# Repacking the interaction features of a raw-Bass DLRM kernel from seven to six contraction tiles, with matching weight layout, copies and scratch placement

A Trainium2 kernel in raw Bass, reviewed for correctness before it was run.

## The reference

~~~python
import numpy as np
import jax
import jax.numpy as jnp
def _softmax(x, axis=-1):
    return jax.nn.softmax(x, axis=axis)
def _gelu(x):
    return jax.nn.gelu(x, approximate=True)
def _silu(x):
    return jax.nn.silu(x)
def _sigmoid(x):
    return jax.nn.sigmoid(x)
def _layernorm(x, axis=-1, eps=1e-05):
    m = jnp.mean(x, axis=axis, keepdims=True)
    v = jnp.var(x, axis=axis, keepdims=True)
    return (x - m) / jnp.sqrt(v + eps)
def _scatter_add(tgt, idx, src, axis=0):
    return tgt.at[idx].add(src)
def _segment_sum(src, seg, n):
    return jax.ops.segment_sum(src, seg, n)
kernel_name = 'mk_rec_standalone_d1_rec_r8_165e10'
def setup_inputs(seed: int=0):
    np.random.seed(seed)
    _w = jnp.asarray
    def _rec_inputs():
        import jax
        import jax.numpy as jnp
        _rk = jax.random.key(seed)
        r_dense_x = -0.00338568 + 1.0005 * jax.random.normal(jax.random.fold_in(_rk, 1), (2048, 13), jnp.float32)
        r_sparse_off = jax.random.randint(jax.random.fold_in(_rk, 2), (26, 2048), 0, 2048, jnp.int32)
        return (r_dense_x, r_sparse_off)
    r_dense_x, r_sparse_off = _rec_inputs()
    def _L0_rec_setup():
        import jax, jax.numpy as jnp
        import numpy as np
        NUM_SPARSE = 26
        EMB_ROWS = 12500
        D = 64
        B = 2048
        NUM_DENSE = 13
        NUM_FEA = NUM_SPARSE + 1
        def _emb_bag_sum(table, idx, off):
            seg = jnp.searchsorted(off, jnp.arange(idx.shape[0]), side='right') - 1
            return jax.ops.segment_sum(table[idx], seg, num_segments=off.shape[0])
        def _forward(dense_x, sparse_off, sparse_idx, emb_tables, W_bot0, b_bot0, W_bot1, b_bot1, W_bot2, b_bot2, W_top0, b_top0, W_top1, b_top1, W_top2, b_top2):
            x = jax.nn.relu(dense_x @ W_bot0 + b_bot0)
            x = jax.nn.relu(x @ W_bot1 + b_bot1)
            x = jax.nn.relu(x @ W_bot2 + b_bot2)
            pooled = jax.vmap(_emb_bag_sum)(emb_tables, sparse_idx, sparse_off)
            T = jnp.concatenate([x[:, None, :], jnp.transpose(pooled, (1, 0, 2))], axis=1)
            Z = jnp.einsum('bik,bjk->bij', T, T)
            li, lj = np.triu_indices(NUM_FEA, k=1)
            z = jnp.concatenate([x, Z[:, li, lj]], axis=1)
            y = jax.nn.relu(z @ W_top0 + b_top0)
            y = jax.nn.relu(y @ W_top1 + b_top1)
            y = y @ W_top2 + b_top2
            return jax.nn.sigmoid(y[:, 0])
        key = jax.random.key(seed)
        ks = jax.random.split(key, 12)
        inp = {}
        inp['dense_x'] = jax.random.normal(ks[0], (B, NUM_DENSE), dtype=jnp.float32)
        inp['sparse_off'] = jnp.tile(jnp.arange(B, dtype=jnp.int64)[None, :], (NUM_SPARSE, 1))
        inp['sparse_idx'] = jax.random.randint(ks[1], (NUM_SPARSE, B), 0, EMB_ROWS, dtype=jnp.int64)
        inp['emb_tables'] = jax.random.uniform(ks[2], (NUM_SPARSE, EMB_ROWS, D), dtype=jnp.float32, minval=-0.01, maxval=0.01)
        def lin(k, fan_in, fan_out):
            lim = (6.0 / (fan_in + fan_out)) ** 0.5
            return jax.random.uniform(k, (fan_in, fan_out), dtype=jnp.float32, minval=-lim, maxval=lim)
        inp['W_bot0'] = lin(ks[3], NUM_DENSE, 512)
        inp['b_bot0'] = jnp.zeros((512,), jnp.float32)
        inp['W_bot1'] = lin(ks[4], 512, 256)
        inp['b_bot1'] = jnp.zeros((256,), jnp.float32)
        inp['W_bot2'] = lin(ks[5], 256, D)
        inp['b_bot2'] = jnp.zeros((D,), jnp.float32)
        inter = NUM_FEA * (NUM_FEA - 1) // 2 + D
        inp['W_top0'] = lin(ks[6], inter, 512)
        inp['b_top0'] = jnp.zeros((512,), jnp.float32)
        inp['W_top1'] = lin(ks[7], 512, 256)
        inp['b_top1'] = jnp.zeros((256,), jnp.float32)
        inp['W_top2'] = lin(ks[8], 256, 1)
        inp['b_top2'] = jnp.zeros((1,), jnp.float32)
        return inp
    _L0_rec_all = _L0_rec_setup()
    _L0_rec_in = {k: v for k, v in _L0_rec_all.items() if k in ('sparse_idx', 'emb_tables', 'W_bot0', 'b_bot0', 'W_bot1', 'b_bot1', 'W_bot2', 'b_bot2', 'W_top0', 'b_top0', 'W_top1', 'b_top1', 'W_top2', 'b_top2')}
    del _L0_rec_all
    return {'r_dense_x': r_dense_x, 'r_sparse_off': r_sparse_off, 'L0_rec_sparse_idx': _L0_rec_in['sparse_idx'], 'L0_rec_emb_tables': _L0_rec_in['emb_tables'], 'L0_rec_W_bot0': _L0_rec_in['W_bot0'], 'L0_rec_b_bot0': _L0_rec_in['b_bot0'], 'L0_rec_W_bot1': _L0_rec_in['W_bot1'], 'L0_rec_b_bot1': _L0_rec_in['b_bot1'], 'L0_rec_W_bot2': _L0_rec_in['W_bot2'], 'L0_rec_b_bot2': _L0_rec_in['b_bot2'], 'L0_rec_W_top0': _L0_rec_in['W_top0'], 'L0_rec_b_top0': _L0_rec_in['b_top0'], 'L0_rec_W_top1': _L0_rec_in['W_top1'], 'L0_rec_b_top1': _L0_rec_in['b_top1'], 'L0_rec_W_top2': _L0_rec_in['W_top2'], 'L0_rec_b_top2': _L0_rec_in['b_top2']}
def reference(r_dense_x, r_sparse_off, L0_rec_sparse_idx, L0_rec_emb_tables, L0_rec_W_bot0, L0_rec_b_bot0, L0_rec_W_bot1, L0_rec_b_bot1, L0_rec_W_bot2, L0_rec_b_bot2, L0_rec_W_top0, L0_rec_b_top0, L0_rec_W_top1, L0_rec_b_top1, L0_rec_W_top2, L0_rec_b_top2):
    import jax
    import jax.numpy as jnp
    def _L0_rec_ref(dense_x, sparse_off, sparse_idx, emb_tables, W_bot0, b_bot0, W_bot1, b_bot1, W_bot2, b_bot2, W_top0, b_top0, W_top1, b_top1, W_top2, b_top2):
        import jax, jax.numpy as jnp
        import numpy as np
        NUM_SPARSE = 26
        EMB_ROWS = 12500
        D = 64
        B = 2048
        NUM_DENSE = 13
        NUM_FEA = NUM_SPARSE + 1
        def _emb_bag_sum(table, idx, off):
            seg = jnp.searchsorted(off, jnp.arange(idx.shape[0]), side='right') - 1
            return jax.ops.segment_sum(table[idx], seg, num_segments=off.shape[0])
        def _forward(dense_x, sparse_off, sparse_idx, emb_tables, W_bot0, b_bot0, W_bot1, b_bot1, W_bot2, b_bot2, W_top0, b_top0, W_top1, b_top1, W_top2, b_top2):
            x = jax.nn.relu(dense_x @ W_bot0 + b_bot0)
            x = jax.nn.relu(x @ W_bot1 + b_bot1)
            x = jax.nn.relu(x @ W_bot2 + b_bot2)
            pooled = jax.vmap(_emb_bag_sum)(emb_tables, sparse_idx, sparse_off)
            T = jnp.concatenate([x[:, None, :], jnp.transpose(pooled, (1, 0, 2))], axis=1)
            Z = jnp.einsum('bik,bjk->bij', T, T)
            li, lj = np.triu_indices(NUM_FEA, k=1)
            z = jnp.concatenate([x, Z[:, li, lj]], axis=1)
            y = jax.nn.relu(z @ W_top0 + b_top0)
            y = jax.nn.relu(y @ W_top1 + b_top1)
            y = y @ W_top2 + b_top2
            return jax.nn.sigmoid(y[:, 0])
        return _forward(dense_x, sparse_off, sparse_idx, emb_tables, W_bot0, b_bot0, W_bot1, b_bot1, W_bot2, b_bot2, W_top0, b_top0, W_top1, b_top1, W_top2, b_top2)
    y = _L0_rec_ref(r_dense_x, r_sparse_off, L0_rec_sparse_idx, L0_rec_emb_tables, L0_rec_W_bot0, L0_rec_b_bot0, L0_rec_W_bot1, L0_rec_b_bot1, L0_rec_W_bot2, L0_rec_b_bot2, L0_rec_W_top0, L0_rec_b_top0, L0_rec_W_top1, L0_rec_b_top1, L0_rec_W_top2, L0_rec_b_top2)
    return y
_drawn_inputs = setup_inputs
def setup_inputs(seed=0):
    import zlib
    import numpy as np
    out = dict(_drawn_inputs(seed))
    spreads = {'L0_rec_b_bot0': (0.0, 0.8),
     'L0_rec_b_bot1': (0.0, 0.8),
     'L0_rec_b_bot2': (0.0, 2.0),
     'L0_rec_b_top0': (0.0, 0.467),
     'L0_rec_b_top1': (0.0, 0.8)}
    factors = {'r_dense_x': 6.814,
     'L0_rec_emb_tables': 8.0,
     'L0_rec_W_bot0': 6.688,
     'L0_rec_W_bot1': 5.025,
     'L0_rec_W_bot2': 5.611,
     'L0_rec_W_top2': 3.123}
    for name, (base, spread) in spreads.items():
        noise = np.random.default_rng([zlib.crc32(name.encode()), seed]).standard_normal(out[name].shape)
        drawn = base * np.exp(spread * noise) if base else spread * noise
        out[name] = jnp.asarray(drawn.astype(out[name].dtype))
    for name, factor in factors.items():
        out[name] = (out[name] * factor).astype(out[name].dtype)
    return out
~~~

## The kernel before

This version passed the check below.

~~~python
from contextlib import ExitStack
import concourse.bass as bass
from concourse import mybir
F32 = mybir.dt.float32
BF16 = mybir.dt.bfloat16
F16 = mybir.dt.float16
I32 = mybir.dt.int32
ALU = mybir.AluOpType
ACT = mybir.ActivationFunctionType
AX = mybir.AxisListType
P = 128
T = 26
FEA = T + 1
ROWS = 12500
D = 64
B = 2048
NB = B // P
HALF = B // 2
STEPS = 2 * NB - 1
DENSE, H0, H1 = 13, 512, 256
Y0, Y1 = 512, 256
CH = 256
NCH = B // CH
HCH = CH // 2
QUAD = 4
NJ = (T + QUAD - 1) // QUAD
FPAD = 32
SUB = 4
UNITS = HCH // (SUB * QUAD)
GB = 2 * SUB * QUAD
BANK = 512
BEATS = 8
ROWS_LEFT = NB + NB // 2 - 1
LAG = NB - 2
def build(nc, off, idx, tables, xT, Wb0, bb0, Wb1, bb1, Wb2, bb2, Wt0, bt0, Wt1, bt1, Wt2, bt2, out):
    with ExitStack() as ctx:
        def sb(name, shape, dt=F32):
            return ctx.enter_context(nc.sbuf_tensor(name, shape, dt))
        def sem(name):
            return ctx.enter_context(nc.semaphore(name))
        featT = sb("featT", [P, FEA * HALF])
        wt0 = sb("wt0", [P, NJ, Y0])
        z = sb("z", [P, 2, NJ, 2, HCH])
        x_sb = sb("x_sb", [DENSE, B])
        still = sb("still", [P, 2, GB, FPAD])
        moving = sb("moving", [P, 2, GB // QUAD, 2, QUAD, T])
        NR = NB * D
        loop = sb("loop", [P, 2 * NR + 16 * P + NR])
        ge_lo = sb("ge_lo", [P, NB, P], BF16)
        eq_hi = sb("eq_hi", [P, NB, NB], BF16)
        lt_hi = sb("lt_hi", [P, NB, NB], BF16)
        lo_all = sb("lo_all", [P, (T + 1) * NB], F16)
        hi_all = sb("hi_all", [P, (T + 1) * NB], F16)
        lo_slot = sb("lo_slot", [P, NB])
        idx_all = sb("idx_all", [P, (T + 2) * NB], I32)
        idx_slot = sb("idx_slot", [P, 2, NB], I32)
        seg = sb("seg", [P, 2, NB])
        k_row = sb("k_row", [1, T * 32], I32)
        ident = sb("ident", [P, P])
        iota_l = sb("iota_l", [P, P], BF16)
        ones = sb("ones", [P, P], BF16)
        zeros = sb("zeros", [P, P], BF16)
        iota_h = sb("iota_h", [P, NB])
        bag_base = sb("bag_base", [P, NB])
        wt2 = sb("wt2", [P, Y1 // P])
        bias = sb("bias", [P, 16])
        cb0, cb1, cb2, ct0, ct1, ct2 = 0, 4, 6, 7, 11, 13
        def parts(tile, *widths):
            at, found = 0, []
            for w in widths:
                found.append(tile[:, at:at + w])
                at += w
            return found
        rows, member, pooled = parts(loop, 2 * NR, 16 * P, NR)
        rows = rows.rearrange("p (a r) -> p a r", a=2)
        member = member.rearrange("p (s b) -> p s b", b=P)
        top0, top1, wt1, y_out = parts(loop, Y0 // P * CH, Y1 // P * CH, Y0 // P * Y1, 2 * CH)
        top0 = top0.rearrange("p (m c) -> p m c", c=CH)
        top1 = top1.rearrange("p (m c) -> p m c", c=CH)
        wt1 = wt1.rearrange("p (k n) -> p k n", n=Y1)
        early = z[:, :, :, :, :].rearrange("p s n h b -> p (s n h b)")
        wb0, wb1, wb2, hid0, hid1 = parts(early, H0, H0 // P * H1, H1 // P * D, H0 // P * CH, H1 // P * CH)
        wb1 = wb1.rearrange("p (k n) -> p k n", n=H1)
        wb2 = wb2.rearrange("p (k n) -> p k n", n=D)
        hid0 = hid0.rearrange("p (m c) -> p m c", c=CH)
        hid1 = hid1.rearrange("p (m c) -> p m c", c=CH)
        wb0 = wb0[0:DENSE, :]
        late = featT[:, (FEA - 8) * HALF:]
        TN = T * NB
        PW = STEPS + LAG
        (thr_raw, thr_i, lo_i, hi_i, idx_raw, idx_base, passed, block_end, k_of_step, k_int, off0, thr) = parts(
            late, B, TN, TN, TN, TN, TN, (NB - 1) * PW, NB, 32, 32, 1, B + 1)
        thr_raw, thr_i, lo_i, hi_i, idx_raw, idx_base, k_int = (
            x.bitcast(I32) for x in (thr_raw, thr_i, lo_i, hi_i, idx_raw, idx_base, k_int))
        thr_raw, passed, k_of_step, k_int, off0, thr = (x[0:T, :] for x in (thr_raw, passed, k_of_step, k_int, off0, thr))
        ps = ctx.enter_context(nc.psum_tensor("ps", [P, 8 * BANK], F32))
        def bank(n, k=1):
            return ps[:, n * BANK:(n + k) * BANK]
        COUNTS = bank(3)[:, 0:NB]
        ACC = (0, 4)
        off_in, idx_in, w_in, x_in = sem("off_in"), sem("idx_in"), sem("w_in"), sem("x_in")
        top_in = sem("top_in")
        consts_ready = sem("consts_ready")
        pool_step = sem("pool_step")
        dve_step = sem("dve_step")
        idx_ready = sem("idx_ready")
        thr_ready = sem("thr_ready")
        thr_turned = sem("thr_turned")
        digit_ready = sem("digit_ready")
        hot_ready = sem("hot_ready")
        counts_ready = sem("counts_ready")
        seg_ready = sem("seg_ready")
        kint_ready = sem("kint_ready")
        krow_in = sem("krow_in")
        slot_ready = sem("slot_ready")
        rows_in = [[sem(f"rows_in_{par}{h}") for h in "ab"] for par in ("even_", "odd_")]
        member_ready = sem("member_ready")
        member_used = sem("member_used")
        acc_read = sem("acc_read")
        turned = sem("turned")
        turned_read = sem("turned_read")
        mlp_made = sem("mlp_made")
        mlp_read = sem("mlp_read")
        staged_dve = sem("staged_dve")
        staged_act = sem("staged_act")
        gram_made = sem("gram_made")
        gram_act = sem("gram_act")
        gram_dve = sem("gram_dve")
        x_placed = sem("x_placed")
        top_made = sem("top_made")
        top_read = sem("top_read")
        out_done = [sem("out_done_a"), sem("out_done_b")]
        pool_held, dve_held, pe_held = sem("pool_held"), sem("dve_held"), sem("pe_held")
        block = ctx.enter_context(nc.Block())
        def stair_registers(engine_type, t):
            _, ks = nc.values_load_multi_w_load_instructions(
                k_row[0:1, bass.ds(t * 32, STEPS)], engines=(engine_type,), min_val=0, max_val=NB - 1,
                skip_runtime_bounds_check_because="k is a count of at most 15 blocks")
            return [nc.s_assert_within(k, max(0, s - NB + 1), min(NB - 1, s),
                                       skip_runtime_bounds_check_because="the staircase stays within the blocks")
                    for s, k in enumerate(ks)]
        def beat_steps(u):
            return range(4 * u, min(4 * u + 4, STEPS))
        def copy_unit(eng, copy, cs, done, unit):
            eng.wait_ge(gram_made, unit + 5)
            slot, par, col = (unit // UNITS) % 2, unit % 2, unit % UNITS * SUB * QUAD
            for c in cs:
                for m in range(QUAD):
                    n = len(range(1 + m, FEA, QUAD))
                    first = c * T + m
                    src = ps[32 * c:32 * c + 32, (4 + 2 * par) * BANK:(6 + 2 * par) * BANK].rearrange(
                        "p (g h j) -> p h g j", h=2, g=SUB)[:, :, :, first:first + (n - 1) * QUAD + 1:QUAD]
                    dst = z[32 * m:32 * m + 32, slot, 0:n, :, col + c:col + SUB * QUAD:QUAD]
                    last = copy(dst.rearrange("p n h g -> p h g n"), src)
            last.then_inc(done, 1)
        def features(first, half=None):
            rows_of = slice(0, P) if half is None else slice(D * half, D * half + D)
            return featT[rows_of, first * HALF:].rearrange("p (f b) -> p b f", b=HALF)
        def stage_moving(copy, batch, half):
            bags = features(1, half)[:, batch * GB:(batch + 1) * GB]
            return copy(moving[D * half:D * half + D, batch % 2, :, half],
                        bags.rearrange("p (g b) f -> p g b f", b=QUAD))
        def gram_unit(unit):
            pe = nc.tensor
            if unit % 2 == 0:
                pe.wait_ge(staged_dve, unit // 2 + 1)
                pe.wait_ge(staged_act, unit // 2 + 1)
            pe.wait_ge(gram_act, unit + 1)
            pe.wait_ge(gram_dve, unit + 1)
            slot = unit // 2 % 2
            for g in range(SUB):
                group = SUB * (unit % 2) + g
                at = (4 + 2 * (unit % 2)) * BANK + 2 * P * g
                last = pe.matmul(ps[:, at:at + 2 * P].rearrange("p (h j) -> p h j", h=2)[:, :, 0:QUAD * T],
                                 still[:, slot, QUAD * group:QUAD * (group + 1)].rearrange("p b f -> p (b f)"),
                                 moving[:, slot, group].rearrange("p h b f -> p h (b f)"), start=True, stop=True)
            last.then_inc(gram_made, 1)
        MLP_FROM = T // 2 - 1 - NCH
        MLP_TILES = (0, 1, 2, 3), (4, 5, 6)
        @block.sync
        def _(sp):
            sp.dma_start(idx_raw, idx).then_inc(idx_in, 16)
            sp.dma_start(thr_raw, off).then_inc(off_in, 16)
            sp.dma_start(x_sb[:, :], xT).then_inc(x_in, 16)
            sp.dma_start(wb0, Wb0).then_inc(x_in, 16)
            sp.dma_start(wb1, Wb1.rearrange("(k p) n -> p k n", p=P)).then_inc(x_in, 16)
            sp.dma_start(wb2, Wb2.rearrange("(k p) n -> p k n", p=P)).then_inc(x_in, 16)
            for col, vec, n, w in ((cb0, bb0, H0, P), (cb1, bb1, H1, P), (cb2, bb2, D, D),
                                   (ct0, bt0, Y0, P), (ct1, bt1, Y1, P), (ct2, bt2, 1, 1)):
                sp.dma_start(bias[0:w, col:col + n // w], vec).then_inc(w_in, 16)
            sp.dma_start(wt2[:, :], Wt2).then_inc(w_in, 16)
            sp.dma_start(wt0[:, :, :], Wt0).then_inc(w_in, 16)
            sp.wait_ge(kint_ready, 1)
            sp.dma_start(k_row[0:1, :].rearrange("a (t s) -> a t s", t=T), k_int).then_inc(krow_in, 16)
            sp.wait_ge(turned_read, T + 2)
            sp.dma_start(wt1, Wt1.rearrange("(k p) n -> p k n", p=P)).then_inc(top_in, 16)
            answer = out.rearrange("a (h c b) -> a c h b", h=2, c=NCH)
            for c in range(NCH):
                sp.wait_ge(top_read, 7 * (c + 1))
                sp.dma_start(answer[:, c], y_out[0:1, (c % 2) * CH:(c % 2 + 1) * CH].rearrange(
                    "a (h b) -> a h b", h=2)).then_inc(out_done[c % 2], 16)
            sp.wait_ge(out_done[0], 16 * NCH // 2)
            sp.wait_ge(out_done[1], 16 * NCH // 2)
        W_IN = 8 * 16
        @block.gpsimd
        def _(pool):
            g = nc.gpsimd
            small = dict(channel_multiplier=0, allow_small_or_imprecise_dtypes=True)
            g.iota(idx_base, [[ROWS, T], [0, NB]], base=0, channel_multiplier=0).then_inc(consts_ready, 1)
            g.memset(ident[:, :], 0.0).then_inc(pool_step, 1)
            pool.wait_ge(pool_step, 1)
            g.affine_select(out=ident[:, :], in_=ident[:, :], compare_op=ALU.not_equal, fill=1.0, base=0,
                            pattern=[[-1, P]], channel_multiplier=1).then_inc(consts_ready, 1)
            g.iota(block_end, [[P, NB]], base=P, **small).then_inc(consts_ready, 1)
            g.iota(iota_l[:, :], [[1, P]], base=0, **small).then_inc(consts_ready, 1)
            g.iota(iota_h[:, :], [[1, NB]], base=0, **small).then_inc(consts_ready, 1)
            g.iota(bag_base[:, :], [[P, NB]], base=0, **small).then_inc(consts_ready, 1)
            g.memset(ones[:, :], 1.0).then_inc(consts_ready, 1)
            g.memset(zeros[:, :], 0.0).then_inc(consts_ready, 1)
            table_rows = tables.rearrange("t r d -> (t r) d")
            with pool.Fori(0, T // 2) as it:
                for par in range(2):
                    for h in range(2):
                        pool.wait_ge(slot_ready, 4 * it + 2 * par + h + 1)
                        pool.sem_inc(pool_held, 1)
                        for k in range(h * NB // 2, (h + 1) * NB // 2):
                            g.indirect_dma_start(
                                rows[:, par, k * D:(k + 1) * D], None, table_rows,
                                bass.IndirectOffsetOnAxis(ap=idx_slot[:, par, k:k + 1], axis=0),
                            ).then_inc(rows_in[par][h], 16)
        CONSTS = 8
        @block.vector
        def _(dve):
            v = nc.vector
            chain = [0]
            def link(ins):
                chain[0] += 1
                ins.then_inc(dve_step, 1)
                dve.wait_ge(dve_step, chain[0])
            dve.wait_ge(idx_in, 16)
            dve.wait_ge(consts_ready, 1)
            v.memset(idx_all[:, TN:], 0)
            v.tensor_tensor(idx_all[:, 0:TN], idx_raw, idx_base, ALU.add).then_inc(idx_ready, 1)
            v.memset(pooled, 0.0).then_inc(acc_read, 1)
            dve.wait_ge(off_in, 16)
            v.memset(lo_all[:, TN:], 0.0)
            v.memset(hi_all[:, TN:], 0.0)
            v.memset(thr[:, 0:1], 0.0)
            v.memset(thr[:, B:B + 1], float(B))
            v.tensor_copy(off0, thr_raw[:, 0:1])
            link(v.tensor_copy(thr[:, 1:B], thr_raw[:, 1:B]))
            s = B // 2
            while s:
                n = B // (2 * s)
                mid = thr[:, s:s + (n - 1) * 2 * s + 1:2 * s]
                left = thr[:, 0:(n - 1) * 2 * s + 1:2 * s]
                right = thr[:, 2 * s:2 * s + (n - 1) * 2 * s + 1:2 * s]
                link(v.tensor_tensor(mid, mid, left, ALU.max))
                link(v.tensor_tensor(mid, mid, right, ALU.min))
                s //= 2
            link(v.tensor_scalar(off0, off0, 0.0, None, ALU.max))
            v.tensor_tensor(thr[:, 0:1], off0, thr[:, 1:2], ALU.min).then_inc(thr_ready, 1)
            dve.wait_ge(consts_ready, CONSTS)
            table = passed.rearrange("p (k j) -> p k j", k=NB - 1)
            v.memset(table[:, :, 0:LAG + 1], 0.0)
            v.memset(table[:, :, LAG + NB:], 1.0)
            starts = thr[:, P:B:P].rearrange("p (k j) -> p k j", k=1).broadcast_to([T, NB - 1, NB - 1])
            ends = block_end[0:T, 0:NB - 1].rearrange("p (k j) -> p k j", j=1).broadcast_to([T, NB - 1, NB - 1])
            link(v.tensor_tensor(table[:, :, LAG + 1:LAG + NB], starts, ends, ALU.is_ge))
            diagonal = passed[:, LAG:LAG + (NB - 1) * (PW - 1)].rearrange("p (k s) -> p s k", k=NB - 1)
            v.memset(k_int, 0)
            link(v.tensor_reduce(k_of_step[:, 0:STEPS], diagonal[:, 0:STEPS, :], AX.X, ALU.add))
            v.tensor_copy(k_int[:, 0:STEPS], k_of_step[:, 0:STEPS]).then_inc(kint_ready, 1)
            dve.wait_ge(thr_turned, 1)
            link(v.tensor_copy(thr_i.rearrange("p (t c) -> p c t", t=T),
                               bank(0)[:, 0:TN].rearrange("p (c t) -> p c t", t=T)))
            link(v.tensor_scalar(lo_i, thr_i, P - 1, None, ALU.bitwise_and))
            link(v.tensor_scalar(hi_i, thr_i, 7, None, ALU.arith_shift_right))
            link(v.tensor_copy(lo_all[:, 0:TN], lo_i))
            link(v.tensor_copy(hi_all[:, 0:TN], hi_i))
            def digits(t):
                hi = hi_all[:, bass.ds(t * NB, NB)].rearrange("p (c h) -> p c h", h=1).broadcast_to([P, NB, NB])
                io = iota_h[:, :].rearrange("p (c h) -> p c h", c=1).broadcast_to([P, NB, NB])
                v.tensor_tensor(eq_hi[:, :, :], hi, io, ALU.is_equal)
                v.tensor_tensor(lt_hi[:, :, :], hi, io, ALU.is_lt)
                v.tensor_copy(lo_slot[:, :], lo_all[:, bass.ds(t * NB, NB)]).then_inc(digit_ready, 1)
                dve.wait_ge(digit_ready, t + 1)
                dve.sem_inc(dve_held, 1)
            def low_digit(c):
                return v.tensor_scalar(ge_lo[:, c, :], iota_l[:, :], lo_slot[:, c:c + 1], None, ALU.is_ge)
            def find_seg(par, t):
                dve.wait_ge(counts_ready, t + 1)
                v.tensor_scalar(seg[:, par, :], COUNTS, -1.0, None, ALU.add).then_inc(seg_ready, 1)
            digits(0)
            for c in range(NB):
                last = low_digit(c)
            last.then_inc(hot_ready, 1)
            find_seg(0, 0)
            def table_sums(par, t):
                ks = stair_registers(mybir.EngineType.DVE, t)
                dve.wait_ge(seg_ready, t + 1)
                dve.sem_inc(dve_held, 1)
                for u in range(BEATS):
                    s1 = beat_steps(u)[-1]
                    seen = STEPS * t + STEPS + (s1 - 16) + 1 if s1 >= 16 else STEPS * t + min(s1 + 16, STEPS - 1) + 1
                    dve.wait_ge(member_used, seen)
                    dve.sem_inc(dve_held, 1)
                    for s in beat_steps(u):
                        last = v.tensor_scalar(member[:, s % 16, :], iota_l[:, :], bag_base[:, bass.ds(ks[s] * -1 + s, 1)],
                                               seg[:, par, bass.ds(ks[s], 1)], ALU.add, ALU.is_equal)
                    last.then_inc(member_ready, 1)
                    if u == 0:
                        digits(t + 1)
                    for c in range(4 * u, min(4 * u + 4, NB)):
                        last = low_digit(c)
                    if u == 3:
                        last.then_inc(hot_ready, 1)
                find_seg(1 - par, t + 1)
            dve.wait_ge(krow_in, 16)
            with dve.Fori(0, T // 2) as it:
                for par in range(2):
                    table_sums(par, 2 * it + par)
            def stage(batch):
                dve.wait_ge(gram_made, 2 * batch + 2)
                v.tensor_copy(still[:, batch % 2, :, 0:FEA], features(0)[:, batch * GB:(batch + 1) * GB])
                stage_moving(v.tensor_copy, batch, 0).then_inc(staged_dve, 1)
            v.memset(still[:, :, :, FEA:], 0.0)
            v.memset(moving[0:D, :, :, 1], 0.0)
            v.memset(moving[D:P, :, :, 0], 0.0)
            dve.wait_ge(turned_read, T + 2)
            stage(0)
            for unit in range(NCH * UNITS):
                if unit % 2 == 0 and unit + 2 < NCH * UNITS:
                    stage(unit // 2 + 1)
                if unit % UNITS == 0 and unit >= 2 * UNITS:
                    dve.wait_ge(top_made, 7 * (unit // UNITS - 2) + 4)
                copy_unit(dve, v.tensor_copy, (3,), gram_dve, unit)
        @block.scalar
        def _(act):
            a = nc.scalar
            def hand_indices(par, t, h):
                w = NB // 2
                a.copy(idx_slot[:, par, h * w:(h + 1) * w],
                       idx_all[:, bass.ds(t * NB + h * w, w)]).then_inc(slot_ready, 1)
            def mlp_tile(c, half, i):
                act.wait_ge(mlp_made, 7 * c + 7 * NCH // 2 * half + i + 1)
                src = bank(6 + i % 2)[:, 0:CH]
                if i < 4:
                    a.activation(hid0[:, i, :], src, ACT.Relu, bias=bias[:, cb0 + i:cb0 + i + 1]).then_inc(mlp_read, 1)
                elif i < 6:
                    a.activation(hid1[:, i - 4, :], src, ACT.Relu,
                                 bias=bias[:, cb1 + i - 4:cb1 + i - 3]).then_inc(mlp_read, 1)
                else:
                    a.activation(featT[D * half:D * half + D, bass.ds(c * CH, CH)], src[0:D, :],
                                 ACT.Relu, bias=bias[0:D, cb2:cb2 + 1]).then_inc(mlp_read, 1)
            def copy_turned(par, t):
                act.wait_ge(turned, t + 1)
                a.copy(featT[:, bass.ds(t * HALF, HALF)], bank(ACC[par], 2)).then_inc(turned_read, 1)
            def table(par, t, tile=None):
                tiles = MLP_TILES[par] if tile else ()
                for i in tiles[:1]:
                    tile(i)
                copy_turned(1 - par, t)
                for i in tiles[1:3]:
                    tile(i)
                act.wait_ge(member_used, t * STEPS + STEPS + ROWS_LEFT)
                hand_indices(par, t + 2, 0)
                for i in tiles[3:]:
                    tile(i)
                act.wait_ge(member_used, t * STEPS + 2 * STEPS)
                hand_indices(par, t + 2, 1)
                a.copy(pooled.rearrange("p (j h d) -> p h j d", h=2, d=D),
                       bank(ACC[par], 2).rearrange("p (h j d) -> p h j d", h=2, d=D)).then_inc(acc_read, 1)
            act.wait_ge(idx_ready, 1)
            for par in range(2):
                for h in range(2):
                    hand_indices(par, par, h)
            act.wait_ge(w_in, W_IN)
            act.wait_ge(thr_turned, 1)
            with act.Fori(0, MLP_FROM) as it:
                for par in range(2):
                    table(par, 2 * it + par)
            for half in range(2):
                with act.Fori(0, NCH // 2) as c:
                    for par in range(2):
                        table(par, 2 * c + (2 * MLP_FROM + NCH * half + par), lambda i: mlp_tile(c, half, i))
            for par in range(2):
                table(par, T - 2 + par)
            copy_turned(1, T)
            def top_tile(c, i):
                act.wait_ge(top_made, 7 * c + i + 1)
                if i < 4:
                    a.activation(top0[:, i, :], bank(i)[:, 0:CH], ACT.Relu,
                                 bias=bias[:, ct0 + i:ct0 + i + 1]).then_inc(top_read, 1)
                elif i < 6:
                    a.activation(top1[:, i - 4, :], bank(i - 4)[:, 0:CH], ACT.Relu,
                                 bias=bias[:, ct1 + i - 4:ct1 + i - 3]).then_inc(top_read, 1)
                else:
                    if c >= 2:
                        act.wait_ge(out_done[c % 2], 16 * (c // 2))
                    a.activation(y_out[0:1, (c % 2) * CH:(c % 2 + 1) * CH], bank(2)[0:1, 0:CH], ACT.Sigmoid,
                                 bias=bias[0:1, ct2:ct2 + 1]).then_inc(top_read, 1)
            def stage(batch):
                act.wait_ge(gram_made, 2 * batch + 2)
                stage_moving(a.copy, batch, 1).then_inc(staged_act, 1)
            act.wait_ge(turned_read, T + 2)
            stage(0)
            for c in range(NCH):
                if c >= 2:
                    act.wait_ge(top_made, 7 * (c - 2) + 4)
                for half in range(2):
                    last = a.copy(z[D:P, c % 2, NJ - 1, half, :],
                                  featT[D * half:D * half + D, c * HCH:(c + 1) * HCH])
                last.then_inc(x_placed, 1)
                for u in range(UNITS):
                    unit = UNITS * c + u
                    if unit % 2 == 0 and unit + 2 < NCH * UNITS:
                        stage(unit // 2 + 1)
                    copy_unit(act, a.copy, (0, 1, 2), gram_act, unit)
                    if c and u:
                        top_tile(c - 1, u - 1)
            for i in range(7):
                top_tile(NCH - 1, i)
        @block.tensor
        def _(pe):
            mm = nc.tensor.matmul
            pe.sem_inc(member_used, STEPS)
            pe.sem_inc(turned_read, 1)
            pe.sem_inc(mlp_read, 1)
            pe.sem_inc(gram_made, 4)
            pe.sem_inc(gram_act, 2)
            pe.sem_inc(gram_dve, 2)
            pe.wait_ge(consts_ready, CONSTS)
            pe.wait_ge(thr_ready, 1)
            for c in range(NB):
                last = nc.tensor.transpose(bank(0)[:, c * T:(c + 1) * T], thr[:, c * P:(c + 1) * P], ident[0:T, 0:T])
            last.then_inc(thr_turned, 1)
            def count(t):
                pe.wait_ge(hot_ready, t + 1)
                for c in range(NB):
                    mm(COUNTS, ones[:, :], lt_hi[:, c, :], start=(c == 0), stop=False)
                for c in range(NB):
                    last = mm(COUNTS, ge_lo[:, c, :], eq_hi[:, c, :], start=False, stop=(c == NB - 1))
                last.then_inc(counts_ready, 1)
            count(0)
            def top_tile(c, i):
                zc = z[:, c % 2].rearrange("p n h b -> p n (h b)")
                if i == 0:
                    pe.wait_ge(x_placed, c + 1)
                    pe.wait_ge(gram_act, UNITS * (c + 1) + 2)
                    pe.wait_ge(gram_dve, UNITS * (c + 1) + 2)
                    if c == 0:
                        pe.wait_ge(top_in, 16)
                if i < 4:
                    if c:
                        pe.wait_ge(top_read, 7 * (c - 1) + (5, 6, 7, 4)[i])
                    dst = bank(i)[:, 0:CH]
                    pairs = [(wt0[:, n, i * P:(i + 1) * P], zc[:, n]) for n in range(NJ)]
                else:
                    pe.wait_ge(top_read, 7 * c + (4, 4, 6)[i - 4])
                    if i < 6:
                        dst = bank(i - 4)[:, 0:CH]
                        pairs = [(wt1[:, k, (i - 4) * P:(i - 3) * P], top0[:, k, :]) for k in range(Y0 // P)]
                    else:
                        dst = bank(2)[0:1, 0:CH]
                        pairs = [(wt2[:, k:k + 1], top1[:, k, :]) for k in range(Y1 // P)]
                for k, (weights, moving) in enumerate(pairs):
                    last = mm(dst, weights, moving, start=(k == 0), stop=(k == len(pairs) - 1))
                last.then_inc(top_made, 1)
            def mlp_tile(c, half, i):
                n7 = 7 * c + 7 * NCH // 2 * half
                pe.wait_ge(mlp_read, n7 + (1, 1, 2, 3, 5, 5, 7)[i])
                if i < 4:
                    pe.sem_inc(pe_held, 1)
                dst = bank(6 + i % 2)[:, 0:CH]
                if i < 4:
                    mm(dst, wb0[:, i * P:(i + 1) * P], x_sb[:, bass.ds(half * HALF + c * CH, CH)],
                       start=True, stop=True).then_inc(mlp_made, 1)
                elif i < 6:
                    for k in range(H0 // P):
                        last = mm(dst, wb1[:, k, (i - 4) * P:(i - 3) * P], hid0[:, k, :],
                                  start=(k == 0), stop=(k == H0 // P - 1))
                    last.then_inc(mlp_made, 1)
                else:
                    for k in range(H1 // P):
                        last = mm(dst[0:D, :], wb2[:, k, :], hid1[:, k, :], start=(k == 0), stop=(k == H1 // P - 1))
                    last.then_inc(mlp_made, 1)
            def turn(par, t):
                pe.wait_ge(acc_read, t + 1)
                for j in range(NB // 2):
                    last = nc.tensor.transpose(bank(ACC[par], 2)[:, j * P:(j + 1) * P],
                                               pooled[:, j * P:(j + 1) * P], ident[:, :])
                last.then_inc(turned, 1)
            def table(par, it, t, tile=None):
                ks = stair_registers(mybir.EngineType.PE, t)
                acc = ACC[par]
                pe.wait_ge(turned_read, t + 1)
                for h in range(2):
                    mm(bank(acc + h)[:, 0:D], zeros[:, :], zeros[:, 0:D], start=True, stop=False, skip_group_check=True)
                pe.wait_ge(rows_in[par][0], 128 * it + 128)
                for u in range(BEATS):
                    if u == 2:
                        turn(1 - par, t)
                        pe.wait_ge(rows_in[par][1], 128 * it + 128)
                    pe.wait_ge(member_ready, t * BEATS + u + 1)
                    for s in beat_steps(u):
                        mm(ps[:, bass.ds(ks[s] * -D + (s * D + acc * BANK), D)], member[:, s % 16, :],
                           rows[:, par, bass.ds(ks[s] * D, D)], start=False, stop=(s == STEPS - 1),
                           skip_group_check=True).then_inc(member_used, 1)
                    if u == 5:
                        count(t + 1)
                    if tile and u % 2 == 0 and u // 2 < len(MLP_TILES[par]):
                        tile(MLP_TILES[par][u // 2])
            pe.wait_ge(krow_in, 16)
            pe.wait_ge(x_in, 64)
            pe.wait_ge(w_in, W_IN)
            with pe.Fori(0, MLP_FROM) as it:
                for par in range(2):
                    table(par, it, 2 * it + par)
            for half in range(2):
                it0 = MLP_FROM + NCH // 2 * half
                with pe.Fori(0, NCH // 2) as c:
                    for par in range(2):
                        table(par, c + it0, 2 * c + (2 * it0 + par), lambda i: mlp_tile(c, half, i))
            for par in range(2):
                table(par, T // 2 - 1, T - 2 + par)
            turn(1, T)
            for c in range(NCH):
                for u in range(UNITS):
                    gram_unit(UNITS * c + u)
                    if c and u:
                        top_tile(c - 1, u - 1)
            for i in range(7):
                top_tile(NCH - 1, i)
_INS = ["off", "idx", "tables", "xT", "Wb0", "bb0", "Wb1", "bb1", "Wb2", "bb2", "Wt0", "bt0", "Wt1", "bt1", "Wt2", "bt2"]
def kernel(r_dense_x, r_sparse_off, L0_rec_sparse_idx, L0_rec_emb_tables, L0_rec_W_bot0, L0_rec_b_bot0,
           L0_rec_W_bot1, L0_rec_b_bot1, L0_rec_W_bot2, L0_rec_b_bot2, L0_rec_W_top0, L0_rec_b_top0,
           L0_rec_W_top1, L0_rec_b_top1, L0_rec_W_top2, L0_rec_b_top2):
    import numpy as np
    import concourse.bacc as bacc
    from concourse.bass_utils import run_bass_kernel_spmd as run
    def column(vec, w):
        return np.ascontiguousarray(np.asarray(vec).reshape(-1, w).T)
    w0 = np.asarray(L0_rec_W_top0)
    wt0 = np.zeros((P, NJ, Y0), w0.dtype)
    row = D
    for i in range(FEA):
        for j in range(i + 1, FEA):
            wt0[32 * ((j - 1) % QUAD) + i, (j - 1) // QUAD] = w0[row]
            row += 1
    wt0[D:P, NJ - 1] = w0[0:D]
    data = {
        "off": np.asarray(r_sparse_off),
        "idx": np.ascontiguousarray(np.asarray(L0_rec_sparse_idx).reshape(T, NB, P).transpose(2, 0, 1).reshape(P, T * NB)),
        "tables": np.asarray(L0_rec_emb_tables),
        "xT": np.ascontiguousarray(np.asarray(r_dense_x).T),
        "Wb0": np.asarray(L0_rec_W_bot0), "bb0": column(L0_rec_b_bot0, P),
        "Wb1": np.asarray(L0_rec_W_bot1), "bb1": column(L0_rec_b_bot1, P),
        "Wb2": np.asarray(L0_rec_W_bot2), "bb2": column(L0_rec_b_bot2, D),
        "Wt0": wt0, "bt0": column(L0_rec_b_top0, P),
        "Wt1": np.asarray(L0_rec_W_top1), "bt1": column(L0_rec_b_top1, P),
        "Wt2": column(L0_rec_W_top2, P), "bt2": column(L0_rec_b_top2, 1),
    }
    nc = bacc.Bacc("TRN2", target_bir_lowering=False, num_devices=1)
    args = [nc.dram_tensor(n, data[n].shape, mybir.dt.from_np(data[n].dtype), kind="ExternalInput").ap() for n in _INS]
    out = nc.dram_tensor("out", (1, B), F32, kind="ExternalOutput").ap()
    build(nc, *args, out)
    result = run(nc, [data], core_ids=[0])
    return result.results[0]["out"].reshape(B)
~~~

## The change

The change packs the upper-triangle pair products, plus the dense vector, into six 128-row contraction tiles instead of seven, which saves one matmul in each of the four first top-layer tiles of every chunk. Each bag's five padding columns in the stationary operand now repeat features 0 to 4. The Gram matmul therefore yields the pairs with j up to 5 on the otherwise idle rows 27 to 31, and only the remaining 21 columns are spread over the four quadrants. The host builds `wt0` in the same layout, the unused corner of `z` is zeroed once, and `hid1` moves into `still` because the smaller `z` can no longer hold it.

~~~diff
--- before.py
+++ after.py
@@ -22,10 +22,11 @@
 CH = 256
 NCH = B // CH
 HCH = CH // 2
 QUAD = 4
-NJ = (T + QUAD - 1) // QUAD
 FPAD = 32
+PAD = FPAD - FEA
+NJ = (T - PAD + QUAD - 1) // QUAD
 SUB = 4
 UNITS = HCH // (SUB * QUAD)
 GB = 2 * SUB * QUAD
 BANK = 512
@@ -78,9 +79,10 @@
         top0 = top0.rearrange("p (m c) -> p m c", c=CH)
         top1 = top1.rearrange("p (m c) -> p m c", c=CH)
         wt1 = wt1.rearrange("p (k n) -> p k n", n=Y1)
         early = z[:, :, :, :, :].rearrange("p s n h b -> p (s n h b)")
-        wb0, wb1, wb2, hid0, hid1 = parts(early, H0, H0 // P * H1, H1 // P * D, H0 // P * CH, H1 // P * CH)
+        wb0, wb1, wb2, hid0 = parts(early, H0, H0 // P * H1, H1 // P * D, H0 // P * CH)
+        hid1 = still[:, :, :, :].rearrange("p s b f -> p (s b f)")[:, 0:H1 // P * CH]
         wb1 = wb1.rearrange("p (k n) -> p k n", n=H1)
         wb2 = wb2.rearrange("p (k n) -> p k n", n=D)
         hid0 = hid0.rearrange("p (m c) -> p m c", c=CH)
         hid1 = hid1.rearrange("p (m c) -> p m c", c=CH)
@@ -144,15 +146,18 @@
         def copy_unit(eng, copy, cs, done, unit):
             eng.wait_ge(gram_made, unit + 5)
             slot, par, col = (unit // UNITS) % 2, unit % 2, unit % UNITS * SUB * QUAD
             for c in cs:
+                src = ps[32 * c:32 * c + 32, (4 + 2 * par) * BANK:(6 + 2 * par) * BANK].rearrange(
+                    "p (g h j) -> p h g j", h=2, g=SUB)
+                dst = z[:, slot, :, :, col + c:col + SUB * QUAD:QUAD].rearrange("p n h g -> p h g n")
+                copy(dst[0:FPAD, :, :, :], src[:, :, :, c * T:c * T + NJ])
                 for m in range(QUAD):
-                    n = len(range(1 + m, FEA, QUAD))
-                    first = c * T + m
-                    src = ps[32 * c:32 * c + 32, (4 + 2 * par) * BANK:(6 + 2 * par) * BANK].rearrange(
-                        "p (g h j) -> p h g j", h=2, g=SUB)[:, :, :, first:first + (n - 1) * QUAD + 1:QUAD]
-                    dst = z[32 * m:32 * m + 32, slot, 0:n, :, col + c:col + SUB * QUAD:QUAD]
-                    last = copy(dst.rearrange("p n h g -> p h g n"), src)
+                    r = FEA if m == 0 else FPAD
+                    n = len(range(1 + PAD + m, FEA, QUAD))
+                    first = c * T + PAD + m
+                    last = copy(dst[32 * m:32 * m + r, :, :, 0:n],
+                                src[0:r, :, :, first:first + (n - 1) * QUAD + 1:QUAD])
             last.then_inc(done, 1)
         def features(first, half=None):
             rows_of = slice(0, P) if half is None else slice(D * half, D * half + D)
             return featT[rows_of, first * HALF:].rearrange("p (f b) -> p b f", b=HALF)
@@ -321,14 +326,16 @@
                 for par in range(2):
                     table_sums(par, 2 * it + par)
             def stage(batch):
                 dve.wait_ge(gram_made, 2 * batch + 2)
-                v.tensor_copy(still[:, batch % 2, :, 0:FEA], features(0)[:, batch * GB:(batch + 1) * GB])
+                bags = features(0)[:, batch * GB:(batch + 1) * GB]
+                v.tensor_copy(still[:, batch % 2, :, 0:FEA], bags)
+                v.tensor_copy(still[:, batch % 2, :, FEA:], bags[:, :, 0:PAD])
                 stage_moving(v.tensor_copy, batch, 0).then_inc(staged_dve, 1)
-            v.memset(still[:, :, :, FEA:], 0.0)
             v.memset(moving[0:D, :, :, 1], 0.0)
             v.memset(moving[D:P, :, :, 0], 0.0)
             dve.wait_ge(turned_read, T + 2)
+            v.memset(z[32:D, :, NJ - 1], 0.0)
             stage(0)
             for unit in range(NCH * UNITS):
                 if unit % 2 == 0 and unit + 2 < NCH * UNITS:
                     stage(unit // 2 + 1)
@@ -545,9 +552,11 @@
     wt0 = np.zeros((P, NJ, Y0), w0.dtype)
     row = D
     for i in range(FEA):
         for j in range(i + 1, FEA):
-            wt0[32 * ((j - 1) % QUAD) + i, (j - 1) // QUAD] = w0[row]
+            n, m = divmod(j - 1 - PAD, QUAD)
+            at = (32 * m + i, n) if j > PAD else (FEA + i, j - 1)
+            wt0[at] = w0[row]
             row += 1
     wt0[D:P, NJ - 1] = w0[0:D]
     data = {
         "off": np.asarray(r_sparse_off),
~~~

## The check

The check is the build for the chip, then a run in the instruction-level simulator with its race detector on. The run must end, and the outputs must be finite and agree with the reference within bounds. The ways it can end:

A. it passes
B. a data race: two accesses to the same memory (SBUF, PSUM or DRAM) that nothing orders, a PSUM bank conflict among them
C. a semaphore race: a wait that different increments can meet, or an increment or clear that is not ordered with a wait and can change what the wait sees
D. deadlock or hang: instructions wait on each other for ever, whether the build finds the cycle, the simulator stops, or the run times out
E. NaN or inf turns up in an output or on the way
F. wrong values: finite, but they differ from the reference by more than the check allows
G. a read of memory that was never written or still holds another tile's data, or an access out of bounds
H. the build refuses the kernel: no space, an operand or instruction that the hardware rules do not allow, or a check of the builder such as low-precision accumulation
I. the chip stops the program with an error

## The review, before the run

**Layout.** `PAD` is 5 and `NJ` is (26-5+3)//4 = 6. Columns jj = j-1 from 5 to 25 number 21.
- Quadrant 0 takes jj = 5, 9, …, 25, so n = 6.
- Quadrants 1, 2 and 3 start at 6, 7 and 8 and take five each. The total is 21.
- The last source index is `c*T+25`, inside the 104 columns written.

Pairs with j ≤ 5 sit at row `FEA + i` (27 to 31), column j-1. `still[..., FEA:]` holds features 0 to 4, and the first copy puts jj = 0..5 into n = 0..5 on rows 0 to 31. The host's `divmod(j - 1 - PAD, QUAD)` and `(FEA + i, j - 1)` match this. The dense rows `wt0[D:P, NJ - 1]` are quadrants 2 and 3 at n = 5, which the copies do not reach because they stop at n = 4.

**Uninitialised reads.**
- Rows 27 to 31 of quadrant 0 at n = 5 are written by the first copy and have zero weight.
- Quadrant 1 at n = 5 is covered for both slots by `v.memset(z[32:D, :, NJ - 1], 0.0)` and never overwritten.
- Quadrants 1 to 3 copy all 32 rows.
- Both `still` slots are filled completely by `stage`, so the removed memset is not missed.

Every unused product is finite and meets a zero weight.

**Scratch aliasing.** `early` now needs 512+1024+128+1024 = 2688 of 3072 words. `hid1` takes 512 of `still`'s 2048.

DVE first writes `still` in `stage(0)`, after `dve.wait_ge(turned_read, T + 2)`. That count is PE's one increment plus ACT's 27 copies. The last copy waits for `turn(1, T)`, which PE issues after its last read of `hid1` and `wb2`. The old early memset of `still` is gone. The new `z` memset stands behind the same wait. PE sees it through the later `staged_dve` and `gram_dve` increments.

**Reuse in flight.** `z` slots are still guarded by `top_made` at 7(c-2)+4 on both engines. `still` and `moving` are still guarded by `gram_made` at 2·batch+2. The new padding copy precedes the instruction that increments `staged_dve`, as the old copy did. No increment count changed.

**PSUM.** ACT reads quadrants 0 to 2 and DVE reads quadrant 3 of the same banks. PE fills the other bank pair. The Trainium skill's PSUM page puts collisions at bank × quadrant, so this remains clean.

**Operands.** Start partitions are 0, 32, 64 or 96, with 27 or 32 rows. The patterns have a partition dimension and three free dimensions, as before. All data is fp32.

**Least trusted place.** In `copy_unit`, `copy(dst[0:FPAD, :, :, :], …)` is followed by the m = 0 copy into `dst[0:FEA, :, :, 0:6]`. The second overwrites 27 rows of the first with no semaphore between them. The parent had no such unsynchronised overlap: even `v.memset(k_int, 0)` is separated from its overwrite by a `link`.

This is write-after-write on one engine, with no read between. ACT and DVE are strict FIFO. The hazard the Trainium skill measures on its VectorE page is read-after-write, where stale data is read. The parent already relies on in-order completion: `last.then_inc(done, 1)` on the final copy stands for all the earlier ones. Under that order the second write lands last and the values are right. PE reads only after `gram_act` and `gram_dve`. The remaining risk is a race detector that demands a wait even for this pair. No other line breaks.

**Numerics.** The products and weights are the same, summed in another order in fp32.

Chances: A 0.60, B 0.32, C 0.01, D 0.01, E 0.01, F 0.02, G 0.01, H 0.02, I 0.00.

Forecast: A

## The result

The version failed with a data race.

~~~text
RaceCondition: Single-core race (core 0)
WRITE(z) without proper synchronization with prior op WRITE(z) which is DVE instruction #1400, but this WRITE is only synchronized with DVE instructions through #1396.
Prior Instruction I-1445 : DVE TensorCopy wait:S[gram_made]>=5 out=[dt.float32@z_set+3:[[3072, 32], [128, 2], [4, 4], [256, 6]]] in=[dt.float32@ps_set+395342:[[4096, 32], [128, 2], [256, 4], [1, 6]]] 
Current Instruction I-1446 : DVE TensorCopy out=[dt.float32@z_set+3:[[3072, 27], [128, 2], [4, 4], [256, 6]]] in=[dt.float32@ps_set+395347:[[4096, 27], [128, 2], [256, 4], [4, 6]]] 
~~~

## The repair

A later version passed the same check. Against the failing version:

~~~diff
--- before.py
+++ after.py
@@ -128,6 +128,8 @@
         gram_made = sem("gram_made")
         gram_act = sem("gram_act")
         gram_dve = sem("gram_dve")
+        spare_act = sem("spare_act")
+        spare_dve = sem("spare_dve")
         x_placed = sem("x_placed")
         top_made = sem("top_made")
         top_read = sem("top_read")
@@ -143,20 +145,24 @@
                     for s, k in enumerate(ks)]
         def beat_steps(u):
             return range(4 * u, min(4 * u + 4, STEPS))
-        def copy_unit(eng, copy, cs, done, unit):
+        def copy_unit(eng, copy, cs, spare, done, unit):
             eng.wait_ge(gram_made, unit + 5)
             slot, par, col = (unit // UNITS) % 2, unit % 2, unit % UNITS * SUB * QUAD
+            banks = ps[:, (4 + 2 * par) * BANK:(6 + 2 * par) * BANK].rearrange("p (g h j) -> p h g j", h=2, g=SUB)
+            def z_of(c):
+                return z[:, slot, :, :, col + c:col + SUB * QUAD:QUAD].rearrange("p n h g -> p h g n")
             for c in cs:
-                src = ps[32 * c:32 * c + 32, (4 + 2 * par) * BANK:(6 + 2 * par) * BANK].rearrange(
-                    "p (g h j) -> p h g j", h=2, g=SUB)
-                dst = z[:, slot, :, :, col + c:col + SUB * QUAD:QUAD].rearrange("p n h g -> p h g n")
-                copy(dst[0:FPAD, :, :, :], src[:, :, :, c * T:c * T + NJ])
-                for m in range(QUAD):
-                    r = FEA if m == 0 else FPAD
-                    n = len(range(1 + PAD + m, FEA, QUAD))
+                last = copy(z_of(c)[0:FPAD], banks[32 * c:32 * c + 32, :, :, c * T:c * T + NJ])
+            last.then_inc(spare, 1)
+            for m in (1, 2, 3, 0):
+                if m == 0:
+                    eng.wait_ge(spare, unit + 1)
+                r = FPAD if m else FEA
+                n = len(range(1 + PAD + m, FEA, QUAD))
+                for c in cs:
                     first = c * T + PAD + m
-                    last = copy(dst[32 * m:32 * m + r, :, :, 0:n],
-                                src[0:r, :, :, first:first + (n - 1) * QUAD + 1:QUAD])
+                    last = copy(z_of(c)[32 * m:32 * m + r, :, :, 0:n],
+                                banks[32 * c:32 * c + r, :, :, first:first + (n - 1) * QUAD + 1:QUAD])
             last.then_inc(done, 1)
         def features(first, half=None):
             rows_of = slice(0, P) if half is None else slice(D * half, D * half + D)
@@ -341,7 +347,7 @@
                     stage(unit // 2 + 1)
                 if unit % UNITS == 0 and unit >= 2 * UNITS:
                     dve.wait_ge(top_made, 7 * (unit // UNITS - 2) + 4)
-                copy_unit(dve, v.tensor_copy, (3,), gram_dve, unit)
+                copy_unit(dve, v.tensor_copy, (3,), spare_dve, gram_dve, unit)
         @block.scalar
         def _(act):
             a = nc.scalar
@@ -423,7 +429,7 @@
                     unit = UNITS * c + u
                     if unit % 2 == 0 and unit + 2 < NCH * UNITS:
                         stage(unit // 2 + 1)
-                    copy_unit(act, a.copy, (0, 1, 2), gram_act, unit)
+                    copy_unit(act, a.copy, (0, 1, 2), spare_act, gram_act, unit)
                     if c and u:
                         top_tile(c - 1, u - 1)
             for i in range(7):
~~~

## Which parts matter

Each of these was run through the same check:

- only the part of the repair at lines 131 to 131 (from `x_placed = sem("x_placed")`) of the failing version: failed with a data race, as before

## Why

**Fault.** In `copy_unit`, the line `copy(dst[0:FPAD, :, :, :], src[:, :, :, c * T:c * T + NJ])` writes rows 0 to 31 of `z` for n = 0 to 5. It exists only to fill rows 27 to 31.

The m = 0 pass of the loop that follows writes `dst[32 * m:32 * m + r, :, :, 0:n]` with r = 27 and n = 6. Its whole output lies inside the first copy's output, and no wait stands between the two.

**Matching the message.**
- The outputs are `[[3072, 32], [128, 2], [4, 4], [256, 6]]` and `[[3072, 27], [128, 2], [4, 4], [256, 6]]`, both at `z_set+3`. Offset 3 is c = 3, slot 0, col 0.
- The wait `S[gram_made]>=5` is `unit + 5` with unit = 0, so this is DVE's first call of `copy_unit`.
- The source 395342 is 96·4096 + 4·512 + 78, and 78 = 3·26 = `c * T`. The source 395347 is five further, `c * T + PAD + m` with m = 0.

**Why "through #1396".** DVE's last wait is on `gram_made` ≥ 5. That value is PE's initial 4 plus the increment of `gram_unit(0)`, which had waited for `staged_dve` ≥ 1. DVE therefore knows only that its own work up to `stage(0)` is done.

Taking `stage(0)`'s last copy as #1396, the three copies of `stage(1)` are #1397 to #1399, and the padding copy is #1400. This agrees with the text. The detector does not take issue order on DVE as ordering these two overlapping writes. It wants a wait that covers the earlier one. This is not shown for every engine: PE's accumulating matmuls, such as those into `COUNTS`, write one region repeatedly with no wait between them, and the parent passed.

The parent's `copy_unit` had no such pair, because its copies within a unit went to disjoint rows or columns.

**Repair.** The padding copies for all `c` now come first, and the last of them carries `then_inc(spare, 1)`. Before m = 0 the engine executes `eng.wait_ge(spare, unit + 1)`. There is one increment per unit, so `unit + 1` means that this unit's padding copies are complete.

For ACT one increment stands for three copies. The passing run shows that the checker accepts this. ACT and DVE have separate semaphores, so one engine's increment cannot meet the other's wait.

This is a real completion wait, not a way of hiding the pair: the same bytes are still written twice, now in a forced order. The lines that do the work are the increment, the wait, the two declarations and the argument passed by the two callers. The declarations alone were run and failed as before.

Hoisting the padding copies lets one wait serve every `c`. The order `(1, 2, 3, 0)` puts disjoint copies between the increment and the wait. By the code that order is not needed for correctness, and keeping m = 0 first behind the wait is not run. `banks`, `z_of` and `r = FPAD if m else FEA` only rewrite the same addresses.

**Not settled.** ACT issues the same pair for c = 0, 1 and 2. The one message names DVE only, so whether ACT's pair would be reported alone is not run. The failing version's output values are not shown either. The passing repair keeps the layout, the zeroing and the `hid1` placement, so none of these fails the check.

## On a chip

Nothing shown settles harm on a chip. The Trainium skill's VectorE page measures stale data for a same-engine read after write with no semaphore, but gives no measurement for two overlapping writes by two instructions. Elsewhere the skill describes the ScalarE and VectorE queues as strict FIFO, which favours the second write landing last. If the order did break, rows 0 to 26 would hold the products of columns n instead of 5 + 4n, and the answers would be wrong.

## The review in hindsight

The review found the exact pair and the mechanism, gave B 0.32, and still forecast A. The step that went wrong is resting the forecast on "Under that order the second write lands last and the values are right." Nothing shown contradicts that sentence itself.

That argues about values, while the check asks whether a wait orders the two accesses. The support offered, that `last.then_inc(done, 1)` stands for all earlier copies, concerns what a completed increment proves to a waiter. It does not show that the next instruction may overwrite without waiting. That the measured hazard is read-after-write was likewise counted in favour of the pair, though nothing stated that the detector objects to no more than that; the review did name this as the remaining risk.

A warning was already in the review: the parent had "no such unsynchronised overlap", and even the overwrite of `k_int` comes after a `link`. That is a hint and not proof, because the same `link` is also needed for the read of `k_of_step` that follows. But the review named nothing in the passing parent that showed the checker accepting such a pair on DVE or ACT. Following the waits would also have shown that none covers the first copy: between the two copies DVE executes none, and its last one, `eng.wait_ge(gram_made, unit + 5)`, in unit 0 reaches back only to `stage(0)`.

The rest of the review, including layout, aliasing and operands, is borne out by the repair, which leaves all of it in place and passes.

## What to carry to other kernels

In raw Bass code, when a change makes one instruction write a wide block and a later one overwrite part of it, compare the two output patterns and look for a wait between them that covers the earlier write, even on the same engine. In this run the race detector did not count issue order on DVE as ordering two overlapping writes; PE's accumulating matmuls into one region passed without such waits. Here an increment on the last of the wide writes and a wait before the first overwrite passed the check, with one semaphore per engine and disjoint copies placed between the two. In another kernel, check that the awaited count can be reached only after every one of the wide writes has completed.
